# A change to a kernel

A Trainium2 kernel in raw Bass. Each change is traced through the code before it is run; then its result is given, and at the end why.

## The inputs

From the reference program:

~~~python
kernel_name = 'mk_xattn_ffn_d1_seqx_r4_51f25f'
~~~

The reference program's inputs, by name, type and shape:

~~~text
x: float32 [4, 512, 512]
itok_BxS_13_99985: int32 [4, 512]
ctx_2048: float32 [4, 512, 512]
L0_ffn_router_w: float32 [8, 512]
L0_ffn_wg: float32 [8, 512, 512]
L0_ffn_wu: float32 [8, 512, 512]
L0_ffn_wd: float32 [8, 512, 512]
~~~

## The kernel

This version passes the check below. Parts that the changes do not touch are left out, as marked.

~~~python
from contextlib import ExitStack
import concourse.bass as bass
from concourse import mybir
ALU = mybir.AluOpType
ACT = mybir.ActivationFunctionType
X = mybir.AxisListType.X
F32 = mybir.dt.float32
F32R = mybir.dt.float32r
BF16 = mybir.dt.bfloat16
F16 = mybir.dt.float16
I16 = mybir.dt.int16
I32 = mybir.dt.int32
U32 = mybir.dt.uint32
P = 128
N = 2048
D = 512
K = D // P
TILES = N // P
E1, E2 = 4, 8
B1 = TILES + E1 - 1
B2 = TILES + E2 - 1
MATS = 3 * E2
ID_STEP = 25000 // E1
EPS = 1e-5
QMAX = 127.0
MAGIC = 12582912.0
ROW = D + 4
SCALE_COL, OFFSET_COL, STEP_COL, CUBE_COL = range(D, D + 4)
EARLY = 1
# ... lines 30 to 36 stand in the diff
    def __add__(self, n):
        return At(self.first + n, self.stride, self.turn)
    def __sub__(self, n):
        return self + -n
    def __mul__(self, n):
        return At(self.first * n, self.stride * n, self.turn)
    def __floordiv__(self, n):
        assert self.stride % n == 0
        return At(self.first // n, self.stride // n, self.turn)
    def __mod__(self, n):
        assert self.stride % n == 0
        return self.first % n
    def __ge__(self, n):
        return self.first >= n
    @property
    def v(self):
        return self.first if self.turn is None else self.turn * self.stride + self.first
    def within(self, low, high, turns=1):
        if self.turn is not None:
            assert low <= self.first, (low, self.first)
            return True
        return low <= self.first < high
def run_ticks(eng, first, last, loop_first, unroll, turns, tick):
    for t in range(first, loop_first):
        tick(At(t))
    with eng.Fori(0, turns) as turn:
        for u in range(unroll):
            tick(At(loop_first + u, unroll, turn))
    for t in range(loop_first + unroll * turns, last + 1):
        tick(At(t))
T1_FIRST, T1_LAST, T1_LOOP, T1_UNROLL, T1_TURNS = -2, B1 + 2, 5, 4, 3
T2_FIRST, T2_LAST, T2_LOOP, T2_UNROLL, T2_TURNS = -2, B2 + 2, 4, 4, 4
assert T1_LOOP + T1_UNROLL * T1_TURNS + 1 <= B1
assert T2_LOOP + T2_UNROLL * T2_TURNS + 2 <= B2
def moe_program(nc, x_in, tokens_in, ctx_in, router_in, weights_in, out):
    with ExitStack() as whole:
        stack = [whole]
        def sb(name, shape, dt):
            return stack[-1].enter_context(nc.sbuf_tensor(name, shape, dt))
        def sem(name):
            return whole.enter_context(nc.semaphore(name))
        x1_rows = nc.dram_tensor("x1_rows", [N, ROW], F32).ap()
        bank = [whole.enter_context(nc.psum_tensor(f"bank{i}", [P, D], F32)) for i in range(8)]
        ternary = sb("ternary", [P, MATS * K * D], BF16)
        ident = sb("ident", [P, P], F32)
        before = sb("before", [P, P], F32)
        ones = sb("ones", [P, P], F32)
        iota_i = sb("iota_i", [P, P], I32)
        iota = sb("iota", [P, P], F32)
        iota16 = sb("iota16", [P, P], F16)
        half_powers = sb("half_powers", [P, 2], F32)
        token1 = sb("token1", [P, TILES], F32)
        token1_i = sb("token1_i", [P, TILES], I32)
        token_ids = sb("token_ids", [P, TILES], I32)
# ... lines 91 to 99 stand in the diff
        small = sb("small", [P, 10, E2], F32)
        table1 = sb("table1", [P, B1], F32)
# ... lines 102 to 108 left out
        expert_f = sb("expert_f", [P, B2], F32)
# ... lines 110 to 113 left out
        abs_sum = sb("abs_sum", [P, MATS], F32)
        w_mean = sb("w_mean", [P, MATS], F32)
        w_scale = sb("w_scale", [P, MATS], F32)
        inputs_in = sem("inputs_in")
        made = sem("made")
        pool_passed, dve_passed, pe_passed = sem("pool_passed"), sem("dve_passed"), sem("pe_passed")
        sorting = sem("sorting")
# ... lines 121 to 126 stand in the diff
            width = n_exp * n_tiles
            m = member[:, 0:width]
            m3 = m.rearrange("p (e t) -> p e t", e=n_exp)
# ... lines 130 to 136 left out
            dve.wait_ge(sort_pe, 2 * lap + 1)
# ... lines 138 to 144 left out
            wide = [P, n_exp, n_tiles]
# ... lines 146 to 155 left out
            dve.scalar_tensor_tensor(place_row[:, 0:n_tiles], place_block[:, 0:n_tiles], -float(P),
                                     place[:, 0:n_tiles], ALU.mult, ALU.add).then_inc(placing, 1)
            row_hot, block_hot = hots
            wide = [P, n_tiles, n_blocks]
            link(dve.tensor_tensor(block_hot[:, :, 0:n_blocks], iota[:, None, 0:n_blocks].to_broadcast(wide),
                                   place_block[:, 0:n_tiles, None].to_broadcast(wide), ALU.is_equal))
# ... lines 162 to 171 stand in the diff
                                   small[:, 4:5, 1:n_exp].to_broadcast(wide), ALU.is_ge))
            link(dve.tensor_reduce(expert_f[:, 0:n_blocks], started, X, ALU.add))
            link(dve.tensor_copy(experts[:, 0:n_blocks], expert_f[:, 0:n_blocks]))
            table_ps = bank[6][:, 0:n_blocks]
            dve.wait_ge(sort_pe, 2 * lap + 2)
            link(dve.tensor_scalar(pad[:, 0:n_blocks], table_ps, 0.0, None, ALU.is_equal))
            link(dve.scalar_tensor_tensor(gather[:, 0:n_blocks], table_ps, -1.0, pad[:, 0:n_blocks],
                                          ALU.add, ALU.add))
            dve.sem_inc(sorted_sem[lap], 1)
# ... lines 181 to 187 stand in the diff
            pe.matmul(bank[7][:, 0:width], ones[:, 0:P], earlier[:, 0:width], start=False, stop=True)
# ... lines 189 to 206 stand in the diff
            hT_lo = sb("hT_lo", [P, D], F32R)
            sil = sb("sil", [P, D], F32)
# ... lines 209 to 222 left out
            def spare(matrix, n, dt):
                first = matrix * K * D
                return ternary[:, first:first + n].bitcast(dt)
            hots1 = (spare(12, TILES * P, F16).rearrange("p (t r) -> p t r", t=TILES),
# ... lines 227 to 235 stand in the diff
            norm1 = sem("norm1")
            h_ready, hT_ready, hT_hi_ready, hT_lo_ready = (sem(n) for n in ("h_ready", "hT_ready", "hT_hi_ready", "hT_lo_ready"))
            a_ready, sil_ready, p_ready = (sem(n) for n in ("a_ready", "sil_ready", "p_ready"))
            pT_ready, pT_hi_ready, pT_lo_ready = (sem(n) for n in ("pT_ready", "pT_hi_ready", "pT_lo_ready"))
            y_ready, x1_ready, mean2_ready, norm2 = (sem(n) for n in ("y_ready", "x1_ready", "mean2_ready", "norm2"))
            squares_ready, x1T_ready, x1T_copied, logits_ready = (sem(n) for n in ("squares_ready", "x1T_ready", "x1T_copied", "logits_ready"))
            largest_ready, step_ready, step_inv, quant_ready = (sem(n) for n in ("largest_ready", "step_ready", "step_inv", "quant_ready"))
# ... lines 243 to 253 stand in the diff
                    sp.dma_start(token_ids[:, :], tokens_in).then_inc(inputs_in, 16)
                    sp.dma_start(router[:, :], router_in).then_inc(inputs_in, 16)
                    for e in range(E1):
                        sp.dma_start(ctx_raw[e], ctx_in[e]).then_inc(ctx_in_sem[e], 16)
                    def load(m):
                        if m >= 2:
                            sp.wait_ge(tern, (m * 4 - 5).v)
                            sp.wait_ge(tern_act, (m - 1).v)
                        sp.dma_start(staged[m % 2][:, :], weights_in[bass.ds(m.v, 1)].rearrange("a p n -> (a p) n"))\
                          .then_inc(staged_in[m % 2], 16)
# ... lines 264 to 269 left out
                def _(pool):
                    pool.iota(iota_i[:, :], [[1, P]], base=0, channel_multiplier=0).then_inc(made, 1)
                    pool.iota(token1_i[:, :], [[P, TILES]], base=1, channel_multiplier=1).then_inc(made, 1)
                    pool.memset(ones[:, :], 1.0).then_inc(made, 1)
# ... lines 274 to 283 left out
                    def tick(t):
                        b = t + 1
                        if b.within(0, B1):
# ... lines 287 to 291 left out
                            pool.tensor_scalar(s[:, 0:1], mv1[b % 2][:, 1:2], EPS, None, ALU.add).then_inc(norm1, 1)
# ... lines 293 to 300 left out
                        if b.within(0, B1):
# ... lines 302 to 311 left out
                            pool.tensor_scalar(r[:, OFFSET_COL:OFFSET_COL + 1], r[:, SCALE_COL:SCALE_COL + 1],
                                               s[:, 1:2], None, ALU.mult).then_inc(quant_ready, 1)
# ... lines 314 to 327 left out
                        if b.within(0, B1):
                            r = row[b % 2]
                            if b >= 2:
                                pool.wait_ge(row_out[b % 2], ((b // 2) * 16).v)
# ... lines 332 to 337 left out
                            pool.indirect_dma_start(x1_rows, bass.IndirectOffsetOnAxis(ap=store_at[b % 2][:, :], axis=0),
                                                    r[:, :], None, bounds_check=N - 1, oob_is_err=False)\
                                .then_inc(row_out[b % 2], 16)
                        b = t - 3
                        if b.within(0, B1):
                            pool.wait_ge(routed, (b * 2 + 2).v)
                            pool.sem_inc(pool_passed, 1)
                            pool.tensor_copy(choice[:, bass.ds(b.v, 1)], best_at[:, 0:1]).then_inc(chosen, 1)
                        b = t - 2
                        if b.within(0, B1):
# ... lines 348 to 350 left out
                            pool.tensor_scalar(s[:, 3:4], s[:, 2:3], 1.0 / D, EPS, ALU.mult, ALU.add).then_inc(norm2, 1)
# ... lines 352 to 357 left out
                            pool.tensor_scalar(s[:, 7:8], s[:, 6:7], s[:, 5:6], None, ALU.mult).then_inc(step_ready, 1)
                            pool.wait_ge(step_ready, (b * 2 + 1).v)
# ... lines 360 to 369 stand in the diff
                    for e in range(E1):
                        act.wait_ge(ctx_in_sem[e], 16)
                        nc.scalar.activation(ctx_hi[:, e * K * D:(e + 1) * K * D], ctx_raw[e], ACT.Copy)\
                            .then_inc(ctx_hi_ready, 1)
                    def sum_abs(m):
                        act.wait_ge(staged_in[m % 2], ((m // 2) * 16 + 16).v)
                        nc.scalar.activation(ternary[:, bass.ds((m * (K * D)).v, K * D)], staged[m % 2][:, :], ACT.Abs,
                                             accum_out=abs_sum[:, bass.ds(m.v, 1)]).then_inc(abs_ready, 1)
                    def scale_part(m):
                        act.wait_ge(tern, (m * 4 + 2).v)
                        nc.scalar.activation(
                            ternary[:, bass.ds((m * (K * D) + DVE_COLS).v, K * D - DVE_COLS)].bitcast(I16),
                            staged[m % 2][:, DVE_COLS:], ACT.Copy, scale=w_scale[:, bass.ds(m.v, 1)])\
                            .then_inc(tern_act, 1)
                    def tick(t):
                        b = t - 1
                        if b.within(0, B1):
                            act.wait_ge(pT_ready, (b + 1).v)
                            nc.scalar.activation(pT_hi[:, :], pT_ps[:, :], ACT.Copy).then_inc(pT_hi_ready, 1)
# ... lines 389 to 397 left out
                        if b.within(0, B1):
# ... lines 399 to 402 left out
                            nc.scalar.activation(h[:, :], x[b % RING][:, :], ACT.Identity, bias=s[:, 2:3],
                                                 scale=s[:, 1:2]).then_inc(h_ready, 1)
# ... lines 405 to 411 left out
                        if b.within(0, B1):
# ... lines 413 to 415 left out
                            nc.scalar.activation(x1T[:, :], x1T_ps[:, :], ACT.Copy).then_inc(x1T_copied, 1)
                        b = t + 1
                        if b.within(0, B1):
                            act.wait_ge(hT_ready, (b + 1).v)
                            if b >= 1:
# ... lines 421 to 427 stand in the diff
                            sum_abs(m)
                    for m in range(EARLY):
                        sum_abs(At(m))
# ... lines 431 to 434 left out
                def _(dve):
                    chain = sem("chain1")
                    count = [0]
                    def link(ins):
                        count[0] += 1
                        ins.then_inc(chain, 1)
                        dve.wait_ge(chain, count[0])
# ... lines 442 to 448 left out
                    for e in range(1, E1):
                        last = dve.tensor_scalar(at_least[:, e * TILES:(e + 1) * TILES], token_ids[:, :],
# ... lines 451 to 453 left out
                    def centre_router():
# ... lines 455 to 457 left out
                        dve.tensor_tensor(router3, router3, router_sum[:, None, :].to_broadcast([P, K, E2]),
                                          ALU.subtract).then_inc(centred, 1)
                    dve.tensor_reduce(router_sum[:, :], router[:, :].rearrange("p (k e) -> p e k", k=K), X,
                                      ALU.add).then_inc(router_sum_ready, 1)
# ... lines 462 to 464 left out
                    dve.sem_inc(table_read, 1)
                    link(dve.tensor_scalar(valid1[:, :], table1[:, :], 0.0, None, ALU.is_gt))
                    def low_halves(e):
                        cols = slice(e * K * D, (e + 1) * K * D)
# ... lines 469 to 495 stand in the diff
                            dve.wait_ge(y_ready, (b + 1).v)
                            if b >= 2:
                                dve.wait_ge(row_out[b % 2], ((b // 2) * 16).v)
                            dve.scalar_tensor_tensor(row[b % 2][:, 0:D], y_ps[:, :], 1.0, x[b % RING][:, :], ALU.mult,
                                                     ALU.add, accum_out=ln2[b % 2][:, 0:1]).then_inc(x1_ready, 1)
                        b = t - 3
                        if b.within(0, B1):
                            dve.wait_ge(logits_ready, (b + 1).v)
                            dve.sem_inc(dve_passed, 1)
                            dve.max(best[:, :], logits_ps[:, 0:E2]).then_inc(routed, 1)
                        b = t - 2
                        if b.within(0, B1):
                            dve.wait_ge(x1_ready, (b + 1).v)
# ... lines 509 to 516 stand in the diff
                            if b >= 1:
                                dve.wait_ge(chosen, b.v)
                            dve.sem_inc(dve_passed, 1)
                            dve.max_index(best_at[:, :], best[:, :], logits_ps[:, 0:E2]).then_inc(routed, 1)
# ... lines 521 to 527 left out
                        b = t - 2
                        if b.within(0, B1):
# ... lines 530 to 540 stand in the diff
                            if b >= 1:
                                dve.wait_ge(pT_ready, b.v)
                            dve.tensor_tensor(p[:, :], a_ps[b % 2][:, :], sil[:, :], ALU.mult).then_inc(p_ready, 1)
# ... lines 544 to 548 left out
                        b = t + 2
                        if b.within(0, B1):
# ... lines 551 to 557 stand in the diff
                            dve.wait_ge(moments1, (b * 2 + 1).v)
                            if b >= 2:
# ... lines 560 to 563 left out
                        if b.within(0, B1):
                            dve.wait_ge(step_ready, (b * 2 + 2).v)
                            dve.reciprocal(ln2[b % 2][:, 8:9], row[b % 2][:, STEP_COL:STEP_COL + 1]).then_inc(step_inv, 1)
# ... lines 567 to 574 left out
                def _(pe):
                    pe.wait_ge(made, MADE)
                    pe.wait_ge(router_sum_ready, 1)
                    pe.matmul(logits_ps[:, 0:E2], ones[:, 0:P], router_sum[:, :], start=True,
# ... lines 579 to 592 stand in the diff
                        return last
                    def expert_of(b):
                        return pe.value_load(expert1[0:1, bass.ds(b.v, 1)], min_val=0, max_val=E1 - 1)
                    def product(ps, hi, lo, e):
                        pairs = [(hi, ctx_hi), (hi, ctx_lo), (lo, ctx_hi)]
                        for n, (left, right) in enumerate(pairs):
                            for k in range(K):
                                last = pe.matmul(ps[:, :], left[:, k * P:(k + 1) * P],
                                                 right[:, bass.ds(e * (K * D) + k * D, D)],
                                                 start=(n == 0 and k == 0), stop=(n == 2 and k == K - 1))
                        return last
                    def tick(t):
# ... lines 605 to 611 left out
                        if b.within(0, B1):
# ... lines 613 to 615 left out
                                pe.wait_ge(p_ready, (b - 1).v)
                            if b.turn is None and b.first < T1_LOOP:
# ... lines 618 to 625 stand in the diff
                            if b >= 1:
                                pe.wait_ge(x1T_copied, b.v)
# ... lines 628 to 635 left out
                        if b.within(0, B1):
# ... lines 637 to 640 left out
                            product(y_ps, pT_hi, pT_lo, e).then_inc(y_ready, 1)
                        b = t - 2
                        if b.within(0, B1):
# ... lines 644 to 646 left out
                            for k in range(K):
                                last = pe.matmul(logits_ps[:, 0:E2], x1T[:, k * P:(k + 1) * P],
                                                 router[:, k * E2:(k + 1) * E2], start=(k == 0), stop=(k == K - 1))
                            last.then_inc(logits_ready, 1)
# ... lines 651 to 653 left out
        with ExitStack() as inner:
            stack.append(inner)
            row_hot2 = sb("row_hot2", [P, B1, P], F16)
            block_hot2 = sb("block_hot2", [P, B1, B2], F16)
# ... lines 658 to 664 stand in the diff
            r8 = sb("r8", [P, D], F32)
            rT = sb("rT", [P, D], BF16)
            fac = [sb(f"fac{i}", [P, 6], F32) for i in range(2)]
            magic = sb("magic", [P, 1], F32)
            gu_mean = sb("gu_mean", [P, E2], F32)
# ... lines 670 to 679 stand in the diff
            g_ps, u_ps = [bank[0], bank[1]], [bank[2], bank[3]]
            tT_ps, rT_ps, d_ps = bank[4], bank[5], bank[6]
            def row_of(b, first, n):
                return x1[:, bass.ds((b * ROW + first).v, n)]
# ... lines 684 to 689 stand in the diff
                            pool.wait_ge(x1_in[b % 2], 16 * (b // 2))
                        pool.indirect_dma_start(x1[:, b * ROW:(b + 1) * ROW], None, x1_rows,
                                                bass.IndirectOffsetOnAxis(ap=gather2[:, b:b + 1], axis=0),
                                                bounds_check=N - 1, oob_is_err=False).then_inc(x1_in[b % 2], 16)
# ... lines 694 to 696 left out
                                                x1[:, b * ROW:b * ROW + D], None,
                                                bounds_check=N - 1, oob_is_err=False).then_inc(out_done, 16)
# ... lines 699 to 704 stand in the diff
                            act.wait_ge(rT_ps_ready, (b + 1).v)
# ... lines 706 to 733 stand in the diff
                    chain = sem("chain2")
                    count = [0]
                    def link(ins):
                        count[0] += 1
                        ins.then_inc(chain, 1)
                        dve.wait_ge(chain, count[0])
                    member3 = member2[:, :].rearrange("p (e t) -> p e t", e=E2)
                    wide = [P, E2, B1]
# ... lines 742 to 811 stand in the diff
                        return last
                    def product(ps, left, e, kind):
                        for k in range(K):
                            last = pe.matmul(ps[:, :], left[:, k * P:(k + 1) * P],
                                             ternary[:, bass.ds(e * (3 * K * D) + (kind * K + k) * D, D)],
# ... lines 817 to 822 stand in the diff
                            if b >= 1:
                                pe.wait_ge(rT_ready, b.v)
                            transpose(rT_ps, r8).then_inc(rT_ps_ready, 1)
                        b = t
                        if b.within(0, B2):
# ... lines 828 to 842 stand in the diff
                            pe.wait_ge(rT_ready, (b + 1).v)
                            if b >= 1:
# ... lines 845 to 851 stand in the diff
    import numpy as np
# ... lines 853 to 873 left out
~~~

## The check

Each version is built for the chip and then run in the instruction-level simulator with its race detector on. The run must end, and the outputs must be finite and agree with the reference within bounds. A version can fail by a data race, a semaphore race, a deadlock, NaN or inf, wrong values, a read of memory that it has not written, or a refusal by the build. The simulator fills memory that was never written with NaN and refuses most reads of bytes that still belong to an earlier tile. The race detector takes semaphore waits and drains, with what follows from them, as order. Queue order serves between TensorE's matmuls and transposes, except in the row-tile case below; on another engine it does not order a compute instruction's write after an earlier compute instruction's read, whatever the distance. It also counts as data races, when nothing orders them, two engines on one PSUM bank and 32-partition quadrant, reads included; two matmuls from different row tiles of one tiling mode into one bank and quadrant; and two Pool instructions in which different Q7 cores both read or both write the same 16 partitions, the cores being counted from each operand's start partition. A wait on an engine's compute instruction covers its earlier compute instructions. Most reads of SBUF or PSUM bytes last written under another tensor's name are refused, padding included.

## Change 1, to the kernel above

~~~diff
--- before.py
+++ after.py
@@ -30,7 +30,6 @@
 MADE = 10
 DVE_COLS = 1024
 RING = 4
-HOT_CHUNK = 4
 class At:
     def __init__(self, first, stride=0, turn=None):
         self.first, self.stride, self.turn = first, stride, turn
@@ -91,9 +90,9 @@
         at_least = sb("at_least", [P, (E1 + 1) * TILES], F32)
         member1 = sb("member1", [P, E1 * TILES], F32)
         member2 = sb("member2", [P, E2 * B1], F32)
-        scan = sb("scan", [P, max(E2 * B1, (E2 - 1) * B2)], F32)
+        scan = sb("scan", [P, E2 * B2], F32)
         earlier = sb("earlier", [P, E2 * B1], F32)
-        placed = sb("placed", [P, E2 * B1], F32)
+        placed = sb("placed", [P, E2 * B2], F32)
         place = sb("place", [P, B1], F32)
         place_block = sb("place_block", [P, B1], F32)
         place_row = sb("place_row", [P, B1], F32)
@@ -121,6 +120,7 @@
         sort_pe = sem("sort_pe")
         placing, hot_ready = sem("placing"), sem("hot_ready")
         sorted1, sorted2 = sem("sorted1"), sem("sorted2")
+        pool_hot_ready = sem("pool_hot_ready")
         sorted_sem = (sorted1, sorted2)
         def sort_vector(dve, link, member, n_exp, n_tiles, n_blocks, tokens, experts, gather, store, hots, lap,
                         meanwhile):
@@ -162,10 +162,9 @@
             dve.tensor_tensor(block_hot[:, :, 0:n_blocks], block_hot[:, :, 0:n_blocks],
                               tokens[:, 0:n_tiles, None].to_broadcast(wide), ALU.mult)
             dve.wait_ge(placing, lap + 1)
-            for t in range(n_tiles):
-                hot = dve.tensor_scalar(row_hot[:, t, :], iota16[:, :], place_row[:, t:t + 1], None, ALU.is_equal)
-                if t % HOT_CHUNK == HOT_CHUNK - 1 or t == n_tiles - 1:
-                    hot.then_inc(hot_ready, 1)
+            for t in range(pool_tiles(n_tiles), n_tiles):
+                dve.tensor_scalar(row_hot[:, t, :], iota16[:, :], place_row[:, t:t + 1], None, ALU.is_equal)\
+                    .then_inc(hot_ready, 1)
             wide = [P, n_blocks, n_exp - 1]
             started = scan[:, 0:n_blocks * (n_exp - 1)].rearrange("p (b e) -> p b e", b=n_blocks)
             link(dve.tensor_tensor(started, iota[:, 0:n_blocks, None].to_broadcast(wide),
@@ -181,7 +180,14 @@
             link(dve.scalar_tensor_tensor(pad[:, 0:n_blocks], pad[:, 0:n_blocks], float(2 * N), table_ps,
                                           ALU.mult, ALU.add))
             link(dve.tensor_scalar(store[:, 0:n_blocks], pad[:, 0:n_blocks], -1.0, None, ALU.add))
-        def sort_tensor(pe, member, n_exp, n_tiles, n_blocks, hots, chunks_before, lap):
+        def pool_tiles(n_tiles):
+            return n_tiles // 2
+        def sort_pool(pool, n_tiles, hots, lap):
+            pool.wait_ge(placing, lap + 1)
+            for t in range(pool_tiles(n_tiles)):
+                pool.tensor_scalar(hots[0][:, t, :], iota16[:, :], place_row[:, t:t + 1], None, ALU.is_equal)\
+                    .then_inc(pool_hot_ready, 1)
+        def sort_tensor(pe, member, n_exp, n_tiles, n_blocks, hots, tiles_before, lap):
             width = n_exp * n_tiles
             pe.wait_ge(sorting, lap + 1)
             pe.matmul(bank[7][:, 0:width], before[:, :], member[:, 0:width], start=True, stop=False)
@@ -189,18 +195,50 @@
             pe.matmul(bank[7][:, 256:256 + n_exp], ones[:, 0:P], small[:, 6, 0:n_exp], start=True,
                       stop=True).then_inc(sort_pe, 1)
             row_hot, block_hot = hots
-            for t in range(n_tiles):
-                if t % HOT_CHUNK == 0:
-                    pe.wait_ge(hot_ready, chunks_before + t // HOT_CHUNK + 1)
-                last = pe.matmul(bank[6][:, 0:n_blocks], row_hot[:, t, :], block_hot[:, t, 0:n_blocks],
-                                 start=(t == 0), stop=(t == n_tiles - 1))
+            n_pool = pool_tiles(n_tiles)
+            for i in range(n_tiles - n_pool):
+                if i < n_pool:
+                    pe.wait_ge(pool_hot_ready, pool_tiles(tiles_before) + i + 1)
+                    pe.matmul(bank[6][:, 0:n_blocks], row_hot[:, i, :], block_hot[:, i, 0:n_blocks],
+                              start=(i == 0), stop=False)
+                pe.wait_ge(hot_ready, tiles_before - pool_tiles(tiles_before) + i + 1)
+                last = pe.matmul(bank[6][:, 0:n_blocks], row_hot[:, n_pool + i, :], block_hot[:, n_pool + i, 0:n_blocks],
+                                 start=False, stop=(i == n_tiles - n_pool - 1))
             last.then_inc(sort_pe, 1)
         ones_wide = sb("ones_wide", [P, E2 * B1], F32)
+        staged = [sb(f"staged{i}", [P, K * D], F32) for i in range(2)]
+        staged_in = [sem(f"staged_in{i}") for i in range(2)]
+        table_read = sem("table_read")
+        row_out = [sem(f"row_out{i}") for i in range(2)]
+        abs_ready, mean_ready, tern, tern_act = (sem(n) for n in ("abs_ready", "mean_ready", "tern", "tern_act"))
+        mean_ps = bank[6]
+        def mean_of(dve, m):
+            one = bass.ds(m.v, 1)
+            dve.wait_ge(mean_ready, (m + 1).v)
+            dve.tensor_scalar(w_mean[:, one], mean_ps[:, bass.ds((m + 64).v, 1)], 1.0 / (D * D), EPS,
+                              ALU.mult, ALU.max).then_inc(tern, 1)
+        def scale_of(dve, m):
+            one = bass.ds(m.v, 1)
+            dve.wait_ge(tern, (m * 4 + 1).v)
+            dve.reciprocal(w_scale[:, one], w_mean[:, one]).then_inc(tern, 1)
+        def sum_mean(pe, m):
+            pe.wait_ge(abs_ready, (m + 1).v)
+            if m >= 1:
+                pe.wait_ge(tern, (m * 4 - 3).v)
+            else:
+                pe.wait_ge(table_read, 1)
+            pe.matmul(mean_ps[:, bass.ds((m + 64).v, 1)], ones[:, 0:P], abs_sum[:, bass.ds(m.v, 1)],
+                      start=True, stop=True).then_inc(mean_ready, 1)
+        def cut(dve, m, scaled):
+            cols = bass.ds((m * (K * D)).v, K * D)
+            dve.wait_ge(tern, scaled.v)
+            dve.wait_ge(tern_act, (m + 1).v)
+            dve.tensor_scalar(ternary[:, cols], ternary[:, cols].bitcast(I16), 1.0, -1.0,
+                              ALU.min, ALU.max).then_inc(tern, 1)
         with ExitStack() as inner:
             stack.append(inner)
             ctx_hi = sb("ctx_hi", [P, E1 * K * D], F32R)
             ctx_lo = sb("ctx_lo", [P, E1 * K * D], F32R)
-            staged = [sb(f"staged{i}", [P, K * D], F32) for i in range(2)]
             x = [sb(f"x{i}", [P, D], F32) for i in range(RING)]
             h = sb("h", [P, D], F32)
             hT_hi = sb("hT_hi", [P, D], F32R)
@@ -227,9 +265,7 @@
                      spare(13, TILES * B2, F16).rearrange("p (t b) -> p t b", t=TILES))
             ctx_raw = [spare(16 + 2 * e, 2 * K * D, F32) for e in range(E1)]
             ctx_in_sem = [sem(f"ctx_in{e}") for e in range(E1)]
-            staged_in = [sem(f"staged_in{i}") for i in range(2)]
             ctx_hi_ready, ctx_lo_ready = sem("ctx_hi_ready"), sem("ctx_lo_ready")
-            table_read = sem("table_read")
             gather_at_ready, store_at_ready = sem("gather_at_ready"), sem("store_at_ready")
             x_in_sem = [sem(f"x_in{i}") for i in range(RING)]
             moments1 = sem("moments1")
@@ -243,11 +279,9 @@
             routed, chosen = sem("routed"), sem("chosen")
             router_sum_ready, router_mean_ready, centred = (
                 sem(n) for n in ("router_sum_ready", "router_mean_ready", "centred"))
-            row_out = [sem(f"row_out{i}") for i in range(2)]
-            abs_ready, mean_ready, tern, tern_act = (sem(n) for n in ("abs_ready", "mean_ready", "tern", "tern_act"))
             hT_ps, pT_ps, x1T_ps, y_ps = bank[0], bank[1], bank[2], bank[3]
             a_ps = [bank[4], bank[5]]
-            mean_ps, logits_ps = bank[6], bank[7]
+            logits_ps = bank[7]
             with nc.Block() as block:
                 @block.sync
                 def _(sp):
@@ -360,10 +394,9 @@
                             pool.sem_inc(pool_passed, 1)
                             pool.tensor_scalar(row[b % 2][:, STEP_COL:STEP_COL + 1], s[:, 7:8], EPS, 1.0 / QMAX,
                                                ALU.max, ALU.mult).then_inc(step_ready, 1)
+                    sort_pool(pool, TILES, hots1, 0)
                     pool.wait_ge(sorted1, 1)
                     run_ticks(pool, T1_FIRST, T1_LAST, T1_LOOP, T1_UNROLL, T1_TURNS, tick)
-                    for i in range(2):
-                        pool.wait_ge(row_out[i], 16 * ((B1 - i + 1) // 2))
                 @block.scalar
                 def _(act):
                     act.preload_act_table(ACT.Silu)
@@ -421,7 +454,7 @@
                                 act.wait_ge(a_ready, b.v)
                             nc.scalar.activation(hT_hi[:, :], hT_ps[:, :], ACT.Copy).then_inc(hT_hi_ready, 1)
                         m = t + (1 + EARLY)
-                        if m.within(EARLY - 1, MATS):
+                        if m.within(EARLY - 1, MATS - 1):
                             scale_part(m)
                         m = t + (2 + EARLY)
                         if m.within(EARLY, MATS):
@@ -469,27 +502,12 @@
                         dve.wait_ge(ctx_hi_ready, e + 1)
                         dve.tensor_tensor(ctx_lo[:, cols], ctx_raw[e], ctx_hi[:, cols].bitcast(F32),
                                           ALU.subtract).then_inc(ctx_lo_ready, 1)
-                    def mean_of(m):
-                        one = bass.ds(m.v, 1)
-                        dve.wait_ge(mean_ready, (m + 1).v)
-                        dve.tensor_scalar(w_mean[:, one], mean_ps[:, bass.ds((m + 64).v, 1)], 1.0 / (D * D), EPS,
-                                          ALU.mult, ALU.max).then_inc(tern, 1)
-                    def scale_of(m):
-                        one = bass.ds(m.v, 1)
-                        dve.wait_ge(tern, (m * 4 + 1).v)
-                        dve.reciprocal(w_scale[:, one], w_mean[:, one]).then_inc(tern, 1)
                     def scale_part(m):
                         one = bass.ds(m.v, 1)
                         dve.wait_ge(tern, (m * 4 + 2).v)
                         dve.tensor_scalar(ternary[:, bass.ds((m * (K * D)).v, DVE_COLS)].bitcast(I16),
                                           staged[m % 2][:, 0:DVE_COLS], w_scale[:, one], None,
                                           ALU.mult).then_inc(tern, 1)
-                    def cut(m):
-                        cols = bass.ds((m * (K * D)).v, K * D)
-                        dve.wait_ge(tern, (m * 4 + 3).v)
-                        dve.wait_ge(tern_act, (m + 1).v)
-                        dve.tensor_scalar(ternary[:, cols], ternary[:, cols].bitcast(I16), 1.0, -1.0,
-                                          ALU.min, ALU.max).then_inc(tern, 1)
                     def tick(t):
                         b = t - 2
                         if b.within(0, B1):
@@ -509,8 +527,8 @@
                             dve.tensor_scalar(ln2[b % 2][:, 1:2], ln2[b % 2][:, 0:1], -1.0 / D, None, ALU.mult)\
                                 .then_inc(mean2_ready, 1)
                         m = t + EARLY
-                        if m.within(EARLY - 1, MATS):
-                            cut(m)
+                        if m.within(EARLY - 1, MATS - 2):
+                            cut(dve, m, m * 4 + 3)
                         b = t - 3
                         if b.within(0, B1):
                             dve.wait_ge(routed, (b * 2 + 1).v)
@@ -530,11 +548,11 @@
                             dve.wait_ge(squares_ready, (b + 1).v)
                             dve.tensor_reduce(ln2[b % 2][:, 4:5], squares[:, :], X, ALU.max).then_inc(largest_ready, 1)
                         m = t + (1 + EARLY)
-                        if m.within(EARLY - 1, MATS):
-                            mean_of(m)
+                        if m.within(EARLY - 1, MATS - 1):
+                            mean_of(dve, m)
                         m = t + (1 + EARLY)
-                        if m.within(EARLY - 1, MATS):
-                            scale_of(m)
+                        if m.within(EARLY - 1, MATS - 1):
+                            scale_of(dve, m)
                         b = t
                         if b.within(0, B1):
                             dve.wait_ge(sil_ready, (b + 1).v)
@@ -551,7 +569,7 @@
                             dve.wait_ge(x_in_sem[b % RING], ((b // RING) * 16 + 16).v)
                             dve.bn_stats(stats1[:, :], x[b % RING][:, :]).then_inc(moments1, 1)
                         m = t + (1 + EARLY)
-                        if m.within(EARLY - 1, MATS):
+                        if m.within(EARLY - 1, MATS - 1):
                             scale_part(m)
                         b = t + 2
                         if b.within(0, B1):
@@ -579,14 +597,6 @@
                               stop=True).then_inc(router_mean_ready, 1)
                     pe.wait_ge(centred, 1)
                     sort_tensor(pe, member1, E1, TILES, B1, hots1, 0, 0)
-                    def sum_mean(m):
-                        pe.wait_ge(abs_ready, (m + 1).v)
-                        if m >= 1:
-                            pe.wait_ge(tern, (m * 4 - 3).v)
-                        else:
-                            pe.wait_ge(table_read, 1)
-                        pe.matmul(mean_ps[:, bass.ds((m + 64).v, 1)], ones[:, 0:P], abs_sum[:, bass.ds(m.v, 1)],
-                                  start=True, stop=True).then_inc(mean_ready, 1)
                     def transpose(ps, src):
                         for k in range(K):
                             last = pe.transpose(ps[:, k * P:(k + 1) * P], src[:, k * P:(k + 1) * P], ident[:, :])
@@ -618,8 +628,8 @@
                                 pe.wait_ge(ctx_lo_ready, e + 1)
                             product(a_ps[b % 2], hT_hi, hT_lo, e).then_inc(a_ready, 1)
                         m = t + (1 + EARLY)
-                        if m.within(EARLY - 1, MATS):
-                            sum_mean(m)
+                        if m.within(EARLY - 1, MATS - 1):
+                            sum_mean(pe, m)
                         b = t - 2
                         if b.within(0, B1):
                             pe.wait_ge(x1_ready, (b + 1).v)
@@ -658,7 +668,7 @@
             hots2 = (row_hot2, block_hot2)
             x1 = sb("x1_slots", [P, B2 * ROW], F32)
             t8 = sb("t8", [P, D], F32)
-            qT = sb("qT", [P, D], BF16)
+            qT = [sb(f"qT{i}", [P, D], BF16) for i in range(2)]
             relu = sb("relu", [P, D], F32)
             relu2 = sb("relu2", [P, D], F32)
             prod = [sb(f"prod{i}", [P, D], F32) for i in range(2)]
@@ -670,10 +680,11 @@
             gu_block = sb("gu_block", [P, B2], F32)
             d_block = sb("d_block", [P, B2], F32)
             out_scale = sb("out_scale", [P, B2], F32)
-            is_expert = sb("is_expert", [P, B2], F32)
+            d_mean = sb("d_mean", [P, E2], F32)
             x1_in = [sem(f"x1_in{i}") for i in range(2)]
             t8_ready, tT_ready, qT_ready = (sem(n) for n in ("t8_ready", "tT_ready", "qT_ready"))
             g_ready, u_ready, relu_ready, relu2_ready = (sem(n) for n in ("g_ready", "u_ready", "relu_ready", "relu2_ready"))
+            size_ready, amax_ready = sem("size_ready"), sem("amax_ready")
             prod_ready, factors, r8_ready, rT_ps_ready, rT_ready = (
                 sem(n) for n in ("prod_ready", "factors", "r8_ready", "rT_ps_ready", "rT_ready"))
             d_ready, out_ready, out_done = sem("d_ready"), sem("out_ready"), sem("out_done")
@@ -684,6 +695,9 @@
             with nc.Block() as block:
                 @block.gpsimd
                 def _(pool):
+                    sort_pool(pool, B1, hots2, 1)
+                    for i in range(2):
+                        pool.wait_ge(row_out[i], 16 * ((B1 - i + 1) // 2))
                     pool.wait_ge(sorted2, 1)
                     for b in range(B2):
                         if b >= 2:
@@ -699,6 +713,10 @@
                     pool.wait_ge(out_done, 16 * B2)
                 @block.scalar
                 def _(act):
+                    last = MATS - 1
+                    act.wait_ge(tern, 4 * MATS - 2)
+                    nc.scalar.activation(ternary[:, last * K * D:].bitcast(I16), staged[last % 2][:, :], ACT.Copy,
+                                         scale=w_scale[:, last:]).then_inc(tern_act, 1)
                     def tick(t):
                         b = t - 2
                         if b.within(0, B2):
@@ -706,28 +724,28 @@
                             if b >= 1:
                                 act.wait_ge(d_ready, b.v)
                             nc.scalar.activation(rT[:, :], rT_ps[:, :], ACT.Copy, bias=-MAGIC).then_inc(rT_ready, 1)
-                        b = t - 1
-                        if b.within(0, B2):
-                            act.wait_ge(factors, (b * 6 + 6).v)
-                            if b >= 1:
-                                act.wait_ge(rT_ps_ready, b.v)
-                            nc.scalar.activation(r8[:, :], prod[b % 2][:, :], ACT.Identity, bias=magic[:, :],
-                                                 scale=fac[b % 2][:, 5:6]).then_inc(r8_ready, 1)
+                        b = t + 2
+                        if b.within(0, B2):
+                            act.wait_ge(x1_in[b % 2], ((b // 2) * 16 + 16).v)
+                            if b >= 1:
+                                act.wait_ge(tT_ready, b.v)
+                            nc.scalar.activation(t8[:, :], row_of(b, 0, D), ACT.Identity, bias=row_of(b, OFFSET_COL, 1),
+                                                 scale=row_of(b, SCALE_COL, 1)).then_inc(t8_ready, 1)
                         b = t
                         if b.within(0, B2):
                             act.wait_ge(g_ready, (b + 1).v)
                             nc.scalar.activation(relu[:, :], g_ps[b % 2][:, :], ACT.Relu).then_inc(relu_ready, 1)
                             act.wait_ge(relu_ready, (b + 1).v)
                             if b >= 1:
-                                act.wait_ge(prod_ready, (b * 2).v)
+                                act.wait_ge(prod_ready, b.v)
                             nc.scalar.activation(relu2[:, :], relu[:, :], ACT.Square).then_inc(relu2_ready, 1)
-                        b = t + 2
-                        if b.within(0, B2):
-                            act.wait_ge(x1_in[b % 2], ((b // 2) * 16 + 16).v)
-                            if b >= 1:
-                                act.wait_ge(tT_ready, b.v)
-                            nc.scalar.activation(t8[:, :], row_of(b, 0, D), ACT.Identity, bias=row_of(b, OFFSET_COL, 1),
-                                                 scale=row_of(b, SCALE_COL, 1)).then_inc(t8_ready, 1)
+                        b = t - 1
+                        if b.within(0, B2):
+                            act.wait_ge(factors, (b * 4 + 4).v)
+                            if b >= 1:
+                                act.wait_ge(rT_ps_ready, b.v)
+                            nc.scalar.activation(r8[:, :], prod[b % 2][:, :], ACT.Identity, bias=magic[:, :],
+                                                 scale=fac[b % 2][:, 3:4]).then_inc(r8_ready, 1)
                     run_ticks(act, T2_FIRST, T2_LAST, T2_LOOP, T2_UNROLL, T2_TURNS, tick)
                 @block.vector
                 def _(dve):
@@ -742,70 +760,80 @@
                     link(dve.tensor_tensor(member3, iota[:, 0:E2, None].to_broadcast(wide),
                                            choice[:, None, :].to_broadcast(wide), ALU.is_equal))
                     link(dve.tensor_tensor(member3, member3, valid1[:, None, :].to_broadcast(wide), ALU.mult))
+                    means = w_mean[:, :].rearrange("p (e k) -> p k e", k=3)
                     def last_weights():
-                        last = MATS - 1
-                        dve.wait_ge(tern_act, MATS)
-                        cols = slice(last * K * D, MATS * K * D)
-                        dve.tensor_scalar(ternary[:, cols], ternary[:, cols].bitcast(I16), 1.0, -1.0,
-                                          ALU.min, ALU.max).then_inc(tern, 1)
+                        cut(dve, At(MATS - 2), At(4 * MATS - 5))
+                        mean_of(dve, At(MATS - 1))
+                        link(dve.tensor_tensor(gu_mean[:, :], means[:, 0, :], means[:, 0, :], ALU.mult))
+                        scale_of(dve, At(MATS - 1))
+                        link(dve.scalar_tensor_tensor(gu_mean[:, :], gu_mean[:, :], QMAX, means[:, 1, :],
+                                                      ALU.mult, ALU.mult))
+                        link(dve.tensor_scalar(d_mean[:, :], means[:, 2, :], 1.0 / (QMAX * QMAX), None, ALU.mult))
                         dve.memset(magic[:, :], MAGIC)
-                        means = w_mean[:, :].rearrange("p (e k) -> p k e", k=3)
-                        link(dve.tensor_tensor(gu_mean[:, :], means[:, 0, :], means[:, 0, :], ALU.mult))
-                        link(dve.tensor_tensor(gu_mean[:, :], gu_mean[:, :], means[:, 1, :], ALU.mult))
                     sort_vector(dve, link, member2, E2, B1, B2, table1, expert2, gather2, store2, hots2, 1,
                                 last_weights)
-                    link(dve.memset(gu_block[:, :], 0.0))
-                    link(dve.memset(d_block[:, :], 0.0))
-                    for e in range(E2):
-                        link(dve.tensor_scalar(is_expert[:, :], expert_f[:, 0:B2], float(e), None, ALU.is_equal))
-                        dve.scalar_tensor_tensor(gu_block[:, :], is_expert[:, :], gu_mean[:, e:e + 1], gu_block[:, :],
-                                                 ALU.mult, ALU.add)
-                        link(dve.scalar_tensor_tensor(d_block[:, :], is_expert[:, :], w_mean[:, 3 * e + 2:3 * e + 3],
-                                                      d_block[:, :], ALU.mult, ALU.add))
+                    cut(dve, At(MATS - 1), At(4 * MATS - 2))
+                    wide = [P, B2, E2]
+                    is_expert = scan[:, 0:B2 * E2].rearrange("p (b e) -> p b e", b=B2)
+                    picked = placed[:, 0:B2 * E2].rearrange("p (b e) -> p b e", b=B2)
+                    link(dve.tensor_tensor(is_expert, iota[:, None, 0:E2].to_broadcast(wide),
+                                           expert_f[:, 0:B2, None].to_broadcast(wide), ALU.is_equal))
+                    for mean, by_block in ((gu_mean, gu_block), (d_mean, d_block)):
+                        link(dve.tensor_tensor(picked, is_expert, mean[:, None, :].to_broadcast(wide), ALU.mult))
+                        link(dve.tensor_reduce(by_block[:, :], picked, X, ALU.add))
                     def tick(t):
+                        b = t - 1
+                        if b.within(0, B2):
+                            dve.wait_ge(prod_ready, (b + 1).v)
+                            dve.tensor_reduce(fac[b % 2][:, 0:1], prod[b % 2][:, :], X, ALU.max,
+                                              apply_absolute_value=True).then_inc(amax_ready, 1)
                         b = t - 3
                         if b.within(0, B2):
                             dve.wait_ge(d_ready, (b + 1).v)
-                            dve.wait_ge(factors, (b * 6 + 6).v)
+                            dve.wait_ge(factors, (b * 4 + 4).v)
                             dve.scalar_tensor_tensor(row_of(b, 0, D), d_ps[:, :], out_scale[:, bass.ds(b.v, 1)], row_of(b, 0, D),
                                                      ALU.mult, ALU.add).then_inc(out_ready, 1)
+                        b = t - 1
+                        if b.within(0, B2):
+                            f = fac[b % 2]
+                            dve.wait_ge(amax_ready, (b + 1).v)
+                            dve.wait_ge(size_ready, (b + 1).v)
+                            dve.tensor_scalar(f[:, 2:3], f[:, 0:1], f[:, 1:2], QMAX * EPS, ALU.mult, ALU.max)\
+                                .then_inc(factors, 1)
+                        b = t
+                        if b.within(0, B2):
+                            dve.tensor_scalar(fac[b % 2][:, 1:2], row_of(b, CUBE_COL, 1), gu_block[:, bass.ds(b.v, 1)], None,
+                                              ALU.mult).then_inc(size_ready, 1)
+                        b = t - 1
+                        if b.within(0, B2):
+                            f = fac[b % 2]
+                            dve.wait_ge(factors, (b * 4 + 1).v)
+                            dve.reciprocal(f[:, 4:5], f[:, 2:3]).then_inc(factors, 1)
+                            dve.tensor_scalar(out_scale[:, bass.ds(b.v, 1)], f[:, 2:3], d_block[:, bass.ds(b.v, 1)], None,
+                                              ALU.mult).then_inc(factors, 1)
+                            dve.wait_ge(factors, (b * 4 + 2).v)
+                            dve.tensor_scalar(f[:, 3:4], f[:, 1:2], f[:, 4:5], QMAX, ALU.mult, ALU.mult)\
+                                .then_inc(factors, 1)
                         b = t + 1
                         if b.within(0, B2):
                             dve.wait_ge(tT_ready, (b + 1).v)
-                            if b >= 1:
-                                dve.wait_ge(u_ready, b.v)
-                            dve.tensor_scalar(qT[:, :], tT_ps[:, :], MAGIC, MAGIC, ALU.add, ALU.subtract)\
+                            if b >= 2:
+                                dve.wait_ge(u_ready, (b - 1).v)
+                            dve.tensor_scalar(qT[b % 2][:, :], tT_ps[:, :], MAGIC, MAGIC, ALU.add, ALU.subtract)\
                                 .then_inc(qT_ready, 1)
                         b = t
                         if b.within(0, B2):
-                            f = fac[b % 2]
                             dve.wait_ge(u_ready, (b + 1).v)
                             dve.wait_ge(relu2_ready, (b + 1).v)
                             if b >= 2:
                                 dve.wait_ge(r8_ready, (b - 1).v)
                             dve.tensor_tensor(prod[b % 2][:, :], u_ps[b % 2][:, :], relu2[:, :], ALU.mult)\
                                 .then_inc(prod_ready, 1)
-                            dve.wait_ge(prod_ready, (b * 2 + 1).v)
-                            dve.tensor_reduce(f[:, 0:1], prod[b % 2][:, :], X, ALU.max, apply_absolute_value=True)\
-                                .then_inc(prod_ready, 1)
-                            dve.tensor_scalar(f[:, 1:2], row_of(b, CUBE_COL, 1), gu_block[:, bass.ds(b.v, 1)], None,
-                                              ALU.mult).then_inc(factors, 1)
-                            dve.wait_ge(factors, (b * 6 + 1).v)
-                            dve.wait_ge(prod_ready, (b * 2 + 2).v)
-                            dve.tensor_scalar(f[:, 2:3], f[:, 0:1], f[:, 1:2], EPS, ALU.mult, ALU.max)\
-                                .then_inc(factors, 1)
-                            dve.wait_ge(factors, (b * 6 + 2).v)
-                            dve.tensor_scalar(f[:, 3:4], f[:, 2:3], 1.0 / QMAX, None, ALU.mult).then_inc(factors, 1)
-                            dve.wait_ge(factors, (b * 6 + 3).v)
-                            dve.reciprocal(f[:, 4:5], f[:, 3:4]).then_inc(factors, 1)
-                            dve.wait_ge(factors, (b * 6 + 4).v)
-                            dve.tensor_scalar(out_scale[:, bass.ds(b.v, 1)], f[:, 3:4], d_block[:, bass.ds(b.v, 1)], None,
-                                              ALU.mult).then_inc(factors, 1)
-                            dve.tensor_scalar(f[:, 5:6], f[:, 1:2], f[:, 4:5], None, ALU.mult).then_inc(factors, 1)
-                    run_ticks(dve, T2_FIRST, T2_LAST + 1, T2_LOOP, T2_UNROLL, T2_TURNS, tick)
+                    run_ticks(dve, T2_FIRST, T2_LAST, T2_LOOP, T2_UNROLL, T2_TURNS, tick)
                 @block.tensor
                 def _(pe):
-                    sort_tensor(pe, member2, E2, B1, B2, hots2, -(-TILES // HOT_CHUNK), 1)
+                    sum_mean(pe, At(MATS - 1))
+                    sort_tensor(pe, member2, E2, B1, B2, hots2, TILES, 1)
                     def transpose(ps, src):
                         for k in range(K):
                             last = pe.transpose(ps[:, k * P:(k + 1) * P], src[:, k * P:(k + 1) * P], ident[:, :])
@@ -817,6 +845,12 @@
                                              start=(k == 0), stop=(k == K - 1))
                         return last
                     def tick(t):
+                        b = t + 1
+                        if b.within(0, B2):
+                            pe.wait_ge(t8_ready, (b + 1).v)
+                            if b >= 1:
+                                pe.wait_ge(qT_ready, b.v)
+                            transpose(tT_ps, t8).then_inc(tT_ready, 1)
                         b = t - 2
                         if b.within(0, B2):
                             pe.wait_ge(r8_ready, (b + 1).v)
@@ -828,15 +862,9 @@
                             e = pe.value_load(expert2[0:1, bass.ds(b.v, 1)], min_val=0, max_val=E2 - 1)
                             pe.wait_ge(qT_ready, (b + 1).v)
                             if b >= 2:
-                                pe.wait_ge(prod_ready, (b * 2 - 3).v)
-                            product(g_ps[b % 2], qT, e, 0).then_inc(g_ready, 1)
-                            product(u_ps[b % 2], qT, e, 1).then_inc(u_ready, 1)
-                        b = t + 1
-                        if b.within(0, B2):
-                            pe.wait_ge(t8_ready, (b + 1).v)
-                            if b >= 1:
-                                pe.wait_ge(qT_ready, b.v)
-                            transpose(tT_ps, t8).then_inc(tT_ready, 1)
+                                pe.wait_ge(prod_ready, (b - 1).v)
+                            product(g_ps[b % 2], qT[b % 2], e, 0).then_inc(g_ready, 1)
+                            product(u_ps[b % 2], qT[b % 2], e, 1).then_inc(u_ready, 1)
                         b = t - 2
                         if b.within(0, B2):
                             e = pe.value_load(expert2[0:1, bass.ds(b.v, 1)], min_val=0, max_val=E2 - 1)
@@ -845,7 +873,7 @@
                                 pe.wait_ge(out_ready, b.v)
                             product(d_ps, rT, e, 2).then_inc(d_ready, 1)
                     pe.wait_ge(sorted2, 1)
-                    pe.wait_ge(tern, 4 * MATS)
+                    pe.wait_ge(tern, 4 * MATS - 1)
                     run_ticks(pe, T2_FIRST, T2_LAST, T2_LOOP, T2_UNROLL, T2_TURNS, tick)
             stack.pop()
 def kernel(x, itok_BxS_13_99985, ctx_2048, L0_ffn_router_w, L0_ffn_wg, L0_ffn_wu, L0_ffn_wd):
~~~

### Trace

**Step 1. Hunks, in order.**
- HOT_CHUNK is dropped. `scan` and `placed` grow to E2*B2 = 184 columns. Semaphore `pool_hot_ready` is added.
- One-hot rows: DVE builds tiles from `pool_tiles(n_tiles)` up, Pool builds the lower half (`sort_pool`), and PE interleaves both in bank 6.
- `staged`, `staged_in`, `table_read`, `row_out`, the `tern` group, `mean_of`, `scale_of`, `sum_mean` and `cut` move outward.
- The Pool `row_out` drain moves to block 2. Block 1 bounds shrink: cut to MATS-2, mean/scale to MATS-1.
- Block 2: `qT` is doubled, `is_expert` goes, `d_mean`, `size_ready` and `amax_ready` come in.
- Act scales matrix 23 and its tick is reordered. `prod_ready` counts 1 per block, `factors` 4.
- DVE: `last_weights`, vectorised block factors, reordered tick, end at T2_LAST. PE: transpose moved first, final wait 4*MATS-1.

**Step 2. One-hot counts.** B1 = 19, B2 = 23, MATS = 24. Lap 0 has 16 tiles: Pool 0..7, DVE 8..15. PE waits `pool_hot_ready` 1..8 and `hot_ready` 1..8. Lap 1 has 19: Pool 9, DVE 10. Waits start at 8+1 on both, reaching 17 and 18, which equal the totals 8+9 and 8+10. At i = 9 only the DVE matmul runs, with stop=True. The only start=True is i = 0 of the Pool half. Counts close.

**Step 3. Does Pool read `place_row` and `iota16` in order?** `pool.wait_ge(placing, lap + 1)` follows the DVE write, and DVE itself already reads `iota16`, so its order carries over. Lap 1's rewrite of `place_row` follows Pool's lap 0 reads through PE's `pool_hot_ready` waits, then `sort_pe` 2, which DVE awaits. All operands are in SBUF and start at partition 0, so the Q7 cores match up.

**Step 4. Weight counts.** In block 1 the cuts cover m = 0..21 and mean, scale and part cover m = 0..22, so `tern` ends at 88+3 = 91. Block 2: `cut(At(22), At(91))` makes 92, mean 23 makes 93, `scale_of` waits 93 and makes 94. Act waits `4 * MATS - 2` = 94 and makes `tern_act` 24. The final cut waits 94 and 24, then makes 95, which PE awaits. PE's `sum_mean(23)` waits `abs_ready` 24 and `tern` 89, which is mean 22 read. The SP load of m = 23 needs `tern` 87 and `tern_act` 22, both reached in block 1. No hang.

**Step 5. Bank 6: does mean 23's read meet PE's one-hot matmuls?** The PSUM page of the Trainium skill makes any two engines on one bank and quadrant a collision. The line calling `meanwhile` is left out, but every line from the `placing` increment to the end of `sort_vector` is printed and none calls it. It is therefore earlier. PE's bank 6 matmuls need `pool_hot_ready` 9, hence `placing` 2, which covers the earlier DVE read. Ordered.

**Step 6. The moved `row_out` drain.** The gathers from `x1_rows` still follow it on Pool. Could block 2 writes land on `row` while a store reads it? The `row` declaration is left out. ctx_hi and ctx_lo take 65536 bytes and x 8192, and `row` is not among the tensors printed before `sil`. Block 2's big buffers sum to 4864+874+47472+2048+2048+4096+4096+2048+1024 = 68570 bytes, plus under 1 KiB. On a stacked allocation they end before `row`. No fault is shown.

**Step 7. Arithmetic.** `gu_mean` carries a factor 127, so f1 and f2 are 127 times the old ones, with floor QMAX*EPS. f3 = f1/f2*127 equals the old scale. `d_mean` carries 1/127², so `out_scale` is old f2*d/127. `is_expert` uses 184 columns of `scan`, which fit, and every step is linked.

**Step 8. DVE tick.** `factors` gives 4 per block: f2, f4, out_scale, f3. Waits 4b+1 and 4b+2 cover the reads. f1(b) overwrites f1(b-2), last read by f3(b-2) in tick b-1. In tick b the wait `amax_ready` >= b is on a reduce issued after that read, so it covers it. f3(b) against Act's r8(b-2): prod(b) waited for `r8_ready` b-1. qT(b) waits `u_ready` b-1, which is u(b-2) on the same slot. The output of b = 22 falls at t = 25 = T2_LAST. No fault.

**Step 9. PE and waits across engines.** In tick t, PE's transpose of t+1 needs t8(t+1) from Act's tick t-1. r8(t-1) needs DVE's step before qT and prod. No cycle appears.

**Step 10. Act tick: single buffer `relu`.** New order: rT(t-2), t8(t+2), relu(t) then Square(t), r8(t-1). Relu(t) overwrites what Square(t-1) reads. Both are on ScalarE, and the check says queue order does not order a write after an earlier read there. What wait proves Square(t-1) finished? The wait `prod_ready` >= b stands after the relu write and before Square, so it is too late. The last `relu_ready` wait before relu(t) stands ahead of Square(t-1), so it does not cover it.

Formerly r8(t-1) stood before relu(t). Its `factors` wait followed prod(t-1), which had waited for `relu2_ready` t. That covered it.

**Step 11. Middle trip, t = 5.** Act first waits `rT_ps_ready` >= 4. PE's transpose of b = 3 waited `r8_ready` >= 4, and r8(3) was issued in Act's tick 4 after Square(4). Square(4) is covered, so relu(5) is safe. This holds for t >= 2: at t = 2, r8(0) was issued after Square(1).

**Step 12. Trip t = 1.** The rT part has b = -1 and is skipped. t8(3) waits `x1_in[1]` >= 32, fed only by Pool's gathers, and `tT_ready` >= 3. PE's transpose of b = 2 waited `t8_ready` 3 and `qT_ready` 2. t8(2) was issued in Act's tick 0 before relu(0) and Square(0). qT(1) was issued in DVE's tick 0 before prod(0), the first instruction to wait `relu2_ready` 1. Relu(1) then waits `g_ready` >= 2; that product waits `qT_ready` 2 only, since `if b >= 2` is false for b = 1. Tick 0 has no r8. No chain reaches Square(0)'s completion, so Square(0) reading `relu` and relu(1) writing it are unordered.

**Step 13. Weighing.** The counts, banks and scaling factors hold. The unordered pair on `relu` at t = 1 exists on every schedule, because no wait supplies the edge. The forecast is a data race on the second block's Relu, met before any wrong value matters.

Verdict before the run: it fails with a data race (chance of passing: 10 in 100).

### Result

The version failed with a data race.

~~~text
RaceCondition: Single-core race (core 0)
READ(ternary) without proper synchronization with prior op WRITE(ternary) which is DVE instruction #30, but this READ is only synchronized with DVE instructions through #28.
Prior Instruction I-1230 : DVE TensorTensor wait:S[chain1]>=17 out=[dt.float16@ternary_set+26624:[[49152, 128], [23, 16], [1, 19]]] in=[dt.float16@ternary_set+26624:[[49152, 128], [23, 16], [1, 19]], dt.float32@token1_set:[[16, 128], [1, 16], [0, 19]]] op=AluOpType.mult 
Current Instruction I-1918 :  PE Matmult wait:S[pool_hot_ready]>=1 out=[dt.float32@bank6_set:[[512, 128], [1, 19]]] in=[dt.float16@ternary_set+26624:[[49152, 128], [1, 19]], dt.float16@ternary_set+24576:[[49152, 128], [1, 128]]] start_tensor_calc=True stop_tensor_calc=False tile_size=(128, 128) tile_position=(0, 0) 
~~~

## Trying a fix

PE's matmul, released by `pool_hot_ready` >= 1, reads `block_hot` while DVE's mult, instruction #30, is unproven. Pool waits only for `placing`, set on the `place_row` write: #28, then the linked `is_equal` #29, then the mult, which increments nothing. The old loop's first wait was on `hot_ready`, issued after the mult; the new loop puts the Pool tile's matmul ahead of that wait. A repair can give PE a DVE increment on the mult or later. Waiting on `hot_ready` first does so for both laps without a new count. Separately, steps 10 to 12 found Square(0) and Relu(1) unordered on `relu`; the run stopped earlier. Taking the `prod_ready` wait before Relu supplies that edge, since prod(b-1) waited for `relu2_ready` >= b.

~~~diff
--- before.py
+++ after.py
@@ -198,9 +198,9 @@
             n_pool = pool_tiles(n_tiles)
             for i in range(n_tiles - n_pool):
+                pe.wait_ge(hot_ready, tiles_before - pool_tiles(tiles_before) + i + 1)
                 if i < n_pool:
                     pe.wait_ge(pool_hot_ready, pool_tiles(tiles_before) + i + 1)
                     pe.matmul(bank[6][:, 0:n_blocks], row_hot[:, i, :], block_hot[:, i, 0:n_blocks],
                               start=(i == 0), stop=False)
-                pe.wait_ge(hot_ready, tiles_before - pool_tiles(tiles_before) + i + 1)
                 last = pe.matmul(bank[6][:, 0:n_blocks], row_hot[:, n_pool + i, :], block_hot[:, n_pool + i, 0:n_blocks],
                                  start=False, stop=(i == n_tiles - n_pool - 1))
@@ -735,8 +735,8 @@
                         if b.within(0, B2):
                             act.wait_ge(g_ready, (b + 1).v)
+                            if b >= 1:
+                                act.wait_ge(prod_ready, b.v)
                             nc.scalar.activation(relu[:, :], g_ps[b % 2][:, :], ACT.Relu).then_inc(relu_ready, 1)
                             act.wait_ge(relu_ready, (b + 1).v)
-                            if b >= 1:
-                                act.wait_ge(prod_ready, b.v)
                             nc.scalar.activation(relu2[:, :], relu[:, :], ACT.Square).then_inc(relu2_ready, 1)
                         b = t - 1
~~~

The first `hot_ready` increment follows the mult on DVE, so PE's wait now covers `block_hot`; the counts 1 to 8 and 9 to 18 stay. DVE builds its tiles without waiting for PE, so no cycle arises. On ScalarE prod(b-1) needs Square(b-1) and r8(b-3), both issued before Relu(b), so the earlier wait cannot hang. The remaining risk is a third fault in the left-out lines or in the rearranged second block. Chance of passing: 83 in 100.

The patched version passed the check.

The run confirms that the patched version passes the check (not run on a chip); it does not prove the Relu hunk alone. The patch cures the reported fault but orders a little more than needed. For each later Pool tile PE also waits for the DVE tile of the same index, where the first `hot_ready` wait covers `block_hot`. Relu now waits for prod(b-1), giving up their overlap; `relu2_ready` >= b would do. The DVE increment that the repair needs does not have to reach PE directly: if Pool waited for one on the mult before its first tile, `pool_hot_ready` would pass that order on.

## Why change 1 failed

The deciding rule is the check's own: a wait on an engine's compute instruction covers its earlier compute instructions, and Pool's semaphore passes on only as much of DVE's work as Pool had waited for. Before the change the chunk wait on `hot_ready` protected both operands.

A chip would be exposed too. By the Trainium skill's overview engines run in parallel and synchronize only through semaphores, so PE could multiply with block masks not yet scaled by `tokens`. How often was not measured.

The trace in hindsight. The right outcome was reached by a wrong cause. Steps 10 to 12 decided it, on `relu`; the reported pair is on `block_hot`, in the first block. Step 13 is false in its forecast, "a data race on the second block's Relu": the run stopped earlier, at PE's first one-hot matmul. Steps 2 and 3 checked counts, `place_row` and `iota16`, but did not ask who orders `block_hot` before that matmul.

The Relu finding recounts correctly for t = 1. The patched version does not have it, since the `prod_ready` wait now stands before Relu. No run shows that race by itself. Step 5 partly rested on left-out lines for where `meanwhile` runs, step 6 for where `row` lies.

To carry over. When part of a producer's work moves to another engine with its own semaphore, list every operand of each consumer and check that the waits ahead of it, taken together, also cover operands the old engine still writes, here `block_hot` beside `row_hot`.
